# A change to a kernel

A Trainium2 kernel in raw Bass. Each change is traced through the code before it is run; then its result is given, and at the end why.

## The inputs

From the reference program:

~~~python
kernel_name = 'mk_recurrent_d1_jaxref_r8_1856e0'
~~~

The reference program's inputs, by name, type and shape:

~~~text
L0_attn_x: float32 [2, 1024, 512]
L0_attn_w_qkv: float32 [1536, 512]
L0_attn_b_qkv: float32 [1536]
L0_attn_w_out: float32 [512, 512]
L0_attn_b_out: float32 [512]
L0_ffn_w_gate: float32 [8, 170, 64]
L0_ffn_w_up: float32 [8, 170, 64]
L0_ffn_w_down: float32 [8, 64, 170]
~~~

## The kernel

This version passes the check below. Parts that the changes do not touch are left out, as marked.

~~~python
import concourse.bass as bass
from concourse import mybir
from contextlib import ExitStack
B, S, D, H = 2, 1024, 512, 32
HD = D // H
T = B * S
P = 128
KT = D // P
CH = 512
NCH = T // CH
TT = CH // P
OC = 8
HO, DO = 1366 // OC, D // OC
HID = OC * HO
HT = -(-HID // P)
GRP = HO // 2
EPS = 1e-5
TRIPLES = [(1, 2, 3), (1, 4, 5), (1, 7, 6), (2, 4, 6), (2, 5, 7), (3, 4, 7), (3, 6, 5)]
QH = 4
# ... lines 20 to 23 left out
ROWS_MAX = ROWS_QK + 3
ROWS_ALL = ROWS_MAX + 2
HALF = P // 2
# ... lines 27 to 32 left out
W_BOUND = 2.0 ** 15
W_LARGEST = 2.0 ** 14
A_SCALE = 2.0 ** -7
# ... lines 36 to 54 left out
NQK = 2 * KT
TILES = NQK + TT
LN_STEPS = 4 + 4 + 1 + 4 + 4
NSIG = 3
RING = 6
NWT = 4 * KT
# ... lines 61 to 79 left out
ROWS_AT = 5
# ... lines 81 to 89 left out
NST = len(STEPS)
COLS = [sum(w for _, _, w in blocks) for _, blocks in STEPS]
DIAG = [n for n, (c, blocks) in enumerate(STEPS) if blocks[0][0] >= 4 * c]
ENDS = [max(n for n, st in enumerate(STEPS) if st[0] == c) for c in range(S // CH)]
# ... lines 94 to 100 stand in the diff
KT_EARLY = KT - 1
PIECES = 12
PROJ_BANKS = [4, 5, 7] * 2 + [4, 5, 0, 1, 2, 3, 7, 4, 5, 6]
FCH = [2, 3, 0, 1]
# ... lines 105 to 108 left out
def position(u, i):
    if u == 0:
        at = i - (i > ROWS_AT)
        return at, at % MRING
# ... lines 113 to 153 left out
def program(nc, x, w_qkv, b_qkv, w_out, b_out, w_gate, w_up, w_down, alibi, out):
    f32, bf16, f16, i32 = mybir.dt.float32, mybir.dt.bfloat16, mybir.dt.float16, mybir.dt.int32
    ALU, ACT, AX = mybir.AluOpType, mybir.ActivationFunctionType, mybir.AxisListType
# ... lines 157 to 163 left out
    o_scr = nc.dram_tensor("o_scr", [B, 2, NQ, P, CH], f32, kind="Internal").ap()
    r_scr = nc.dram_tensor("r_scr", [B, 2, NQ, QH, CH], f32, kind="Internal").ap()
# ... lines 166 to 168 left out
    with top:
        def alloc(stack, name, shape, dt):
            return stack.enter_context(nc.sbuf_tensor(name, shape, dt))
        def sem(name):
            return top.enter_context(nc.semaphore(name))
        psum = top.enter_context(nc.psum_tensor("psum", [P, 8, CH], f32))
        banks = [psum[:, i, :] for i in range(8)]
        identf = alloc(top, "identf", [P, P], f32)
# ... lines 177 to 181 left out
        ones = alloc(top, "ones", [P, P], f32)
        primer = alloc(top, "primer", [P, 16], f32)
        wscale = alloc(top, "wscale", [P, 4], f32)
# ... lines 185 to 189 left out
        OW = alloc(top, "OW", [P, 2, KT, D], f16)
# ... lines 191 to 202 left out
        at = [0]
# ... lines 204 to 206 left out
        MG = take(N_MG).bitcast(f16).rearrange("p (t w h) -> p t w h", t=KT, w=2)
        MD = take(N_MD).bitcast(f16).rearrange("p (t d) -> p t d", t=HT)
# ... lines 209 to 213 left out
        NG, ND = 2 * 2 * OC * DO, OC * HO
        GN = shared[0:GRP, 0:NG].rearrange("p (w g j d) -> p w g j d", w=2, g=2, j=OC)
        DN = shared[:, NG:NG + ND].rearrange("p (j d) -> p j d", j=OC)
# ... lines 217 to 219 left out
        one = ExitStack()
# ... lines 221 to 223 left out
        wslot = [(wnat, wroom)[i // 2][:, i % 2 * KT * D:(i % 2 + 1) * KT * D].rearrange("p (t d) -> p t d", t=KT) for i in range(4)]
        NMDN = OC // 2 * ND
        MDn = wnat[:, 0:NMDN // 2].bitcast(bf16).rearrange("p (k i d) -> p k i d", k=OC // 2, i=OC)
        TTs = wnat[:, NMDN // 2:NMDN // 2 + ND].bitcast(bf16).rearrange("p (w j o) -> p w j o", w=2, j=OC)
        dneg = MDn[:, 0]
        gneg = TTs[0:GRP, 1].rearrange("p j o -> p (j o)")[:, 0:NG // 2]
        qk_stage = [alloc(one, f"qk_stage{i}", [P, 2, CH], f16) for i in range(2)]
        rest = [alloc(one, f"rest{i}", [P, CH], f32) for i in range(2)]
        v_stage = [alloc(one, f"v_stage{i}", [P, D], f32) for i in range(2)]
# ... lines 233 to 238 left out
        newton = alloc(one, "newton", [P, 2, TT], f32)
        b_col = alloc(one, "b_col", [P, 3 * KT], f32)
        bs_col = alloc(one, "bs_col", [P, NQK], f32)
        bv_row = alloc(one, "bv_row", [P, D], f32)
# ... lines 243 to 248 stand in the diff
        biased = alloc(one, "biased", [P, 4], f32)
        both = alloc(one, "both", [P, 2], f32)
        inverse = alloc(one, "inverse", [P, 2], f32)
        rounded = alloc(one, "rounded", [P, 2], f32)
# ... lines 253 to 258 left out
        dump = [QKs[i // 2][:, i % 2].rearrange("p h t -> p (h t)").bitcast(bf16) for i in range(4)]
# ... lines 260 to 264 left out
        bo_row = alloc(two, "bo_row", [P, D], f32)
        den = alloc(two, "den", [P, NCH, P], f32)
# ... lines 267 to 288 left out
        x_rows = [probs[j + 1] for j in range(NCH)]
        s_const = sem("s_const")
        x_tile_loaded = [sem(f"x_tile_loaded{i}") for i in range(TT)]
        x_loaded = sem("x_loaded")
        w0_loaded = [sem(f"w0_loaded{i}") for i in range(KT)]
        w_loaded = [sem(f"w_loaded{i}") for i in range(4)]
        ffn_loaded = sem("ffn_loaded")
# ... lines 296 to 300 left out
        xl_done = sem("xl_done")
        x_kept = [sem(f"x_kept{i}") for i in range(2)]
        squared = sem("squared")
        sum_done = sem("sum_done")
# ... lines 305 to 310 stand in the diff
        wl_done = sem("wl_done")
        asum_done = sem("asum_done")
        mean_ready = sem("mean_ready")
# ... lines 314 to 322 left out
        mdt_done = sem("mdt_done")
        md_done = sem("md_done")
        tile_done = sem("tile_done")
        evac_done = sem("evac_done")
# ... lines 327 to 330 left out
        f_filled = sem("f_filled")
# ... lines 332 to 338 left out
        x_rows_loaded = [sem(f"x_rows_loaded{i}") for i in range(NCH)]
# ... lines 340 to 359 left out
        num_loaded = [sem(f"num_loaded{i}") for i in range(NCH)]
        rec_loaded = [sem(f"rec_loaded{i}") for i in range(NCH)]
        num_late = [sem(f"num_late{i}") for i in range(NCH)]
        rec_late = [sem(f"rec_late{i}") for i in range(NCH)]
        tok_loaded = [sem(f"tok_loaded{i}") for i in range(NCH)]
# ... lines 365 to 373 left out
        last_done = sem("last_done")
        fin_stored = sem("fin_stored")
        NTT = 4
# ... lines 377 to 384 stand in the diff
        f_banks = [banks[i] for i in (6, 0, 2, 1, 3)]
# ... lines 386 to 402 stand in the diff
                return og, kt, W16[:, 0, kt, og * D:(og + 1) * D], W16[:, 1, kt, og * D:(og + 1) * D]
            return og, kt, OW[:, 0, kt, :], OW[:, 1, kt, :]
        def stack_uses(t):
            return (t // SLOTS + 1) * NLOAD * 16
# ... lines 407 to 418 stand in the diff
            def next_x(c):
                sp.wait_ge(xt_done, c * KT)
                sp.dma_start(xin[:], xf[c * CH:(c + 1) * CH, :].rearrange("(t p) d -> p t d", p=P)).then_inc(x_loaded, 16)
# ... lines 422 to 448 left out
            def store_gated(j, t):
                n = j * TT + t
                sp.wait_ge(f_evac, j * FTILES + 2 * HT + t + 1)
                rows = slice(FCH[j] * CH + t * P, FCH[j] * CH + (t + 1) * P)
                sp.dma_start(g_scr[rows, :], g_stage[n % 2]).then_inc(g_stored[n % 2], 16)
                sp.wait_ge(y_done, n + 1)
                sp.dma_start(y_scr[rows, :], y_stage[n % 2]).then_inc(y_stored[n % 2], 16)
            def x_again(j):
                c = FCH[j]
                sp.wait_ge(f_filled, (j - 2) * FTILES + 2 * HT)
                sp.wait_ge(x_kept[c], 16)
# ... lines 460 to 477 stand in the diff
                if c < 2:
                    sp.wait_ge(xl_done, c * KT + KT)
                    sp.dma_start(x_scr[c], X16[c][:].rearrange("p a k t -> p (a k t)")).then_inc(x_kept[c], 16)
                store_qkv(c)
                if c + 2 < NCH:
                    next_x(c + 2)
            sp.wait_ge(c_stored, 16)
            for i in range(2):
                sp.wait_ge(qk_stored[i], 16 + NCH * KT * 16)
                sp.wait_ge(v_stored[i], 16 + NCH * TT // 2 * 16)
# ... lines 488 to 492 left out
            sp.wait_ge(mg_done, OC)
# ... lines 494 to 497 left out
            def denominators(c, k0, k1):
                src = o_scr[c // 2, c % 2].rearrange("q (h x d) t -> x d (q h) t", x=2, d=HD)[1, 0]
                sp.dma_start(den[32 * k0:32 * k1, c, :], src[8 * k0:8 * k1].rearrange("n (a t) -> n a t", t=P)).then_inc(den_loaded, 16)
# ... lines 501 to 503 left out
            def reciprocals(c, k0, k1, signal):
                for kt in range(k0, k1):
                    src = r_scr[c // 2, c % 2, 2 * kt:2 * kt + 2].rearrange("u h t -> (u h) t").unsqueeze(1)
                    sp.dma_start(rec_of[c][kt], src.to_broadcast([2 * QH, HD, CH])).then_inc(signal, 16)
            def sums(c, k0, k1, signal):
                for kt in range(k0, k1):
                    src = o_scr[c // 2, c % 2, 2 * kt:2 * kt + 2].rearrange("u (h x d) t -> x (u h) d t", x=2, d=HD)
# ... lines 511 to 595 left out
        def _(pool):
# ... lines 597 to 612 left out
            for u in range(2):
                rows = slice(u * HALF, (u + 1) * HALF)
# ... lines 615 to 639 left out
            for c in range(2):
                pool.wait_ge(num_loaded[c], KT * 16)
                pool.wait_ge(rec_loaded[c], KT * 16)
                for kt in range(KT):
                    nc.gpsimd.tensor_tensor(num[c][:, kt, :], num[c][:, kt, :], rec_of[c][kt], ALU.mult).then_inc(att_done, 1)
# ... lines 645 to 651 left out
        def _(act):
# ... lines 653 to 655 left out
            def split_x(c, kt):
                if c >= 2 and kt == 0:
                    act.wait_ge(x_kept[c % 2], 16)
                act.wait_ge(xt_done, c * KT + kt + 1)
                nc.scalar.activation(X16[c % 2][:, 0, kt, :], banks[(SIDE_X[c] + kt) % 2], ACT.Identity, scale=X_SCALE).then_inc(xh_done, 1)
            def high_weight(n):
                og, kt, hi, _ = weight(n)
                act.wait_ge(scale_ready, og + 1)
                act.wait_ge(wt_done, n + 1)
                src = wt_bank(n) if n < 2 * KT else banks[SIDE_W[n] % 2]
# ... lines 666 to 672 stand in the diff
                src = banks[(SIDE_TERN + n) % 2].bitcast(bf16)[:, 0:OC * (GRP + 1)].rearrange("p (j g o) -> p j g o", g=2, o=GRP + 1)
                nc.scalar.activation(TTs[:, w, jq * (OC // 2):(jq + 1) * (OC // 2), :].rearrange("p j (g o) -> p j g o", g=2),
                                     src[:, :, :, 0:GRP], ACT.Identity).then_inc(tt_copied, 1)
            def place_down(i):
                for k in range(OC):
                    j, sign = OCT[k][i]
                    rows = slice(DO * (k % 2), DO * (k % 2 + 1))
                    nc.scalar.mul(MDn[rows, k // 2, i, :], dtern[rows, j, :], sign).then_inc(mdn_act, 1)
            def copy_down(m):
                rows = hidden_rows(m)
                act.wait_ge(mdt_done, m + 1)
                nc.scalar.activation(MD[0:rows, m, :], banks[(SIDE_DOWN + m) % 2][0:rows].bitcast(bf16)[:, 0:D], ACT.Identity).then_inc(md_done, 1)
            def sizes():
                act.wait_ge(ffn_loaded, 6 * 16)
                act.wait_ge(asum_done, 1)
                for w in range(2):
                    nc.scalar.activation(gtern[:, w].rearrange("p g j d -> p (g j d)"), GN[:, w].rearrange("p g j d -> p (g j d)"), ACT.Abs,
                                         accum_out=asum[0:GRP, w:w + 1]).then_inc(asum_done, 1)
                nc.scalar.activation(dtern[0:DO].rearrange("p j d -> p (j d)"), DN[0:DO].rearrange("p j d -> p (j d)"), ACT.Abs,
                                     accum_out=asum[0:DO, 2:3]).then_inc(asum_done, 1)
            def evacuate(c, m):
                act.wait_ge(tile_done, c * TILES + m + 1)
                act.wait_ge(q3_done, c * NQK + m + 1)
                nc.scalar.activation(rest[m % 2][:], ring_bank(c * TILES + m), ACT.Identity, bias=bs_col[:, m:m + 1], scale=QK_SCALE).then_inc(q1_done, 1)
# ... lines 697 to 718 stand in the diff
                    if c < 2 and 2 - c <= m < 2 - c + KT:
                        high_weight((2 + c) * KT + m - 2 + c)
                    if c == 2 and 1 <= m <= NTT:
                        copy_ternary(m - 1)
                    if c == 2 and m == NTT + 1:
                        act.wait_ge(tern_dn, 1)
                    if c == 2 and m > NTT:
# ... lines 726 to 744 stand in the diff
                act.wait_ge(pv_done, t * NST + n + 1)
                if t == 0 and pair == 0 and 1 <= n <= NCH:
                    act.wait_ge(y_done, n * TT)
                nc.scalar.activation(probs[n % PSLOTS][:, 2 * pair:2 * pair + 2, 0:COLS[n]], s_bank[pair][:, :, 0:COLS[n]],
# ... lines 749 to 753 left out
            def tangent(j, p):
# ... lines 755 to 762 left out
                if j * FSIG + t >= NSIG:
                    if t < NSIG:
                        act.wait_ge(f_evac, j * FTILES - NSIG + t + 1)
                    elif t < HT + NSIG:
# ... lines 767 to 769 left out
                nc.scalar.activation(hid[t % NSIG][0:n], f_bank(tile)[0:n], ACT.Tanh, scale=scale[0:n, 0:1]).then_inc(f_sig, 1)
            def high(j, t):
                n = hidden_rows(t)
# ... lines 773 to 778 stand in the diff
                    exponential(t, n, pair)
                    if pair == 1 and n == LAG - 2 and t > 0:
                        copy_out(t - 1, 1, ENDS[1])
# ... lines 782 to 793 left out
        def _(dve):
            scaled = [0]
            meant = [0]
            def link(ins, signal, count):
                count[0] += 1
                ins.then_inc(signal, 1)
                dve.wait_ge(signal, count[0])
            def normalise_x(c, stage):
                base = c * LN_STEPS
                if stage == 0:
                    if c:
                        dve.wait_ge(x_loaded, c * 16)
                    for t in range(TT):
                        if c == 0:
                            dve.wait_ge(x_tile_loaded[t], 16)
                        nc.vector.bn_stats(stats[:, t, :], xin[:, t, :]).then_inc(ln_step, 1)
                if stage == 1:
                    dve.wait_ge(ln_step, base + 4)
                    for t in range(TT):
                        nc.vector.bn_aggr(moments[:, t, :], stats[:, t, :]).then_inc(ln_step, 1)
                if stage == 2:
                    dve.wait_ge(ln_step, base + 8)
                    nc.vector.tensor_scalar(var_eps[:], moments[:, :, 1], EPS, None, ALU.add).then_inc(ln_step, 1)
                if stage == 3:
                    dve.wait_ge(std_done, c + 1)
                    nc.vector.reciprocal(rstd0[:], std[:]).then_inc(ln_step, 1)
                    dve.wait_ge(ln_step, base + 10)
                    nc.vector.tensor_tensor(newton[:, 0], var_eps[:], rstd0[:], ALU.mult).then_inc(ln_step, 1)
                    dve.wait_ge(ln_step, base + 11)
                    nc.vector.scalar_tensor_tensor(out=newton[:, 1], in0=newton[:, 0], scalar=-0.5, in1=rstd0[:],
                                                   op0=ALU.mult, op1=ALU.mult).then_inc(ln_step, 1)
                    dve.wait_ge(ln_step, base + 12)
                    nc.vector.scalar_tensor_tensor(out=rstd[:], in0=newton[:, 1], scalar=1.5, in1=rstd0[:],
                                                   op0=ALU.add, op1=ALU.mult).then_inc(ln_step, 1)
                if stage == 4:
                    dve.wait_ge(ln_step, base + 13)
                    for t in range(TT):
                        nc.vector.tensor_scalar(xin[:, t, :], xin[:, t, :], moments[:, t, 0:1], rstd[:, t:t + 1],
                                                ALU.subtract, ALU.mult).then_inc(ln_step, 1)
            def split_x(c, kt):
                dve.wait_ge(xh_done, c * KT + kt + 1)
                nc.vector.scalar_tensor_tensor(out=X16[c % 2][:, 1, kt, :], in0=banks[(SIDE_X[c] + kt) % 2], scalar=X_SCALE, in1=X16[c % 2][:, 0, kt, :],
                                               op0=ALU.mult, op1=ALU.subtract).then_inc(xl_done, 1)
            def low_weight(n):
                og, kt, hi, lo = weight(n)
                dve.wait_ge(wh_done, n + 1)
                src = wt_bank(n) if n < 2 * KT else banks[SIDE_W[n] % 2]
# ... lines 841 to 849 stand in the diff
                nc.vector.tensor_scalar(wscale[:, one].bitcast(i32), biased[:, one].bitcast(i32), EXPONENT, None, ALU.bitwise_and).then_inc(scale_ready, 1)
            def inverse_of(n, factor, out, signal):
                one = slice(n, n + 1)
# ... lines 853 to 865 stand in the diff
                inverse_of(0, 1.0 / INV_SCALE, exp_scale, (c_ready, 1))
            def value_scales():
                scale_of(2)
                dve.wait_ge(scale_ready, 3)
                link(nc.vector.tensor_scalar(bvs_row[:], bv_row[:], wscale[:, 2:3], X_SCALE, ALU.mult, ALU.mult), scale_step, scaled)
            def out_scales():
                scale_of(3)
                dve.wait_ge(scale_ready, 4)
                link(nc.vector.tensor_scalar(rounded[:, 1:2], wscale[:, 2:3], A_SCALE, None, ALU.mult), scale_step, scaled)
                link(nc.vector.tensor_tensor(both[:, 1:2], rounded[:, 1:2], wscale[:, 3:4], ALU.mult), scale_step, scaled)
                inverse_of(1, 1.0, out_scale, (scale_step, 1))
                scaled[0] += 1
            def ffn_scales():
                dve.wait_ge(mean_ready, 1)
                nc.vector.tensor_scalar(mean[:], banks[SIDE_MEAN % 2][:, 0:3], 1.0 / (OC * HO * DO), None, ALU.mult).then_inc(mean_read, 1)
                dve.wait_ge(mean_read, 1)
                nc.vector.tensor_scalar(half[:], mean[:], 0.5, None, ALU.mult)
                nc.vector.tensor_scalar(gate_half[:], mean[:, 0:1], 0.5 / X_SCALE, None, ALU.mult)
                link(nc.vector.tensor_tensor(gu_scale[:], mean[:, 0:1], mean[:, 1:2], ALU.mult), mean_step, meant)
                nc.vector.tensor_scalar(down_half[:], gu_scale[:], mean[:, 2:3], 0.5 / (X_SCALE * X_SCALE * H_SCALE), ALU.mult, ALU.mult).then_inc(mean_read, 1)
                link(nc.vector.tensor_scalar(nhalf[:], mean[:], -0.5, None, ALU.mult), mean_step, meant)
                dve.wait_ge(mean_read, 2)
                dve.wait_ge(scale_step, scaled[0])
                nc.vector.tensor_tensor(fin_scale[:], out_scale[:], down_half[:], ALU.mult).then_inc(fin_ready, 1)
# ... lines 890 to 901 left out
            def place_gate_up(k):
                for i in range(OC):
                    j, sign = OCT[k][i]
                    rows = slice(DO * (i % 2), DO * (i % 2 + 1))
                    last = nc.vector.tensor_scalar(MG[rows, i // 2, :, k * HO:(k + 1) * HO], TTs[rows, :, j, :], sign, None, ALU.mult)
                last.then_inc(mg_done, 1)
            def place_down(i):
                for k in range(OC):
                    j, sign = OCT[k][i]
                    rows = slice(DO * (k % 2), DO * (k % 2 + 1))
                    nc.vector.tensor_scalar(MDn[rows, k // 2, i, :], dtern[rows, j, :], sign, None, ALU.mult).then_inc(mdn_dve, 1)
            def third(c, m):
                dve.wait_ge(q1_done, c * NQK + m + 1)
                dve.wait_ge(qk_stored[m % 2], c * (KT * 16) + m // 2 * 16 + 16)
                nc.vector.tensor_copy(qk_stage[m % 2][:, 0, :], rest[m % 2][:]).then_inc(evac_done, 1)
            def values(c, t):
                dve.wait_ge(tile_done, c * TILES + NQK + t + 1)
                dve.wait_ge(v_stored[t % 2], c * (TT // 2 * 16) + t // 2 * 16 + 16)
                nc.vector.tensor_tensor(v_stage[t % 2][:].rearrange("p (q d h) -> p q h d", q=NQ, h=QH),
                                        ring_bank(c * TILES + NQK + t).rearrange("p (q h d) -> p q h d", q=NQ, h=QH),
                                        bvs_row[:].rearrange("p (q h d) -> p q h d", q=NQ, h=QH), ALU.add).then_inc(evac_done, 1)
# ... lines 923 to 942 stand in the diff
                    if c < 2 and 2 - c <= m < 2 - c + KT:
                        low_weight((2 + c) * KT + m - 2 + c)
                    if c == 1 and m == 6:
# ... lines 946 to 965 stand in the diff
                at, bank = position(t, i)
                s = t % 2
                dve.wait_ge(max_filled, at + 1)
                if i == ROWS_AT:
                    dve.wait_ge(m_stacked, t * 32)
                    nc.vector.tensor_copy(mrows[:], m_bank[bank][0:2 * QH * KB, 0:P // 2].bitcast(f16)).then_inc(max_read, 1)
# ... lines 972 to 974 left out
                if masked_tile(qb, k0, keys):
                    dve.wait_ge(s_const, CONSTS)
                    dve.wait_ge(max_read, at - 1 + MRING)
                    for hh in range(n):
                        cols = slice(hh * keys, (hh + 1) * keys)
                        last = nc.vector.tensor_tensor_reduce(out=mshown[at % 2][:, cols], in0=m_bank[bank][:, cols], in1=ahead[:, CH - keys:], scale=1.0,
                                                              scalar=LOWEST, op0=ALU.add, op1=ALU.max, accum_out=dst[:, hh, :])
                    last.then_inc(max_read, 1)
# ... lines 983 to 985 left out
            def parts(t):
# ... lines 987 to 993 left out
                nc.vector.tensor_scalar(high, found, -1.0 / M_SCALE, None, ALU.mult).then_inc(max_step, 1)
# ... lines 995 to 1026 left out
            def invert(c, k0, k1, loads):
                dve.wait_ge(den_loaded, loads * 16)
                rows = den[32 * k0:32 * k1, c, :]
# ... lines 1030 to 1085 left out
            for n in range(11, NCH * TT):
                finish(n)
        @block.tensor
        def _(pe):
            def side(k):
                if k >= 2:
                    pe.wait_ge(*SIDES[k - 2])
                return banks[k % 2]
            def transpose_x(c, kt):
                if kt == 0:
                    pe.wait_ge(ln_step, (c + 1) * LN_STEPS)
                bank = side(SIDE_X[c] + kt)
# ... lines 1098 to 1108 stand in the diff
                else:
                    bank = wt_bank(n)
                    if n > KT:
                        pe.wait_ge(wl_done, n - KT)
                for t in range(TT):
                    last = nc.tensor.transpose(bank[:, t * P:(t + 1) * P], wslot[og][:, t, kt * P:(kt + 1) * P], identf[:])
# ... lines 1115 to 1143 stand in the diff
                last.then_inc(tile_done, 1)
            def value(c, t):
                tok, cols = slice(t * P, (t + 1) * P), slice(2 * D, 3 * D)
                bank = ring_bank(c * TILES + NQK + t)
                if c == 0 and t == 0:
                    pe.wait_ge(wl_done, 3 * KT)
                free(c * TILES + NQK + t)
                for kt in range(KT):
                    nc.tensor.matmul(bank, X16[c % 2][:, 0, kt, tok], W16[:, 0, kt, cols], start=(kt == 0), stop=False)
                    nc.tensor.matmul(bank, X16[c % 2][:, 0, kt, tok], W16[:, 1, kt, cols], start=False, stop=False)
                    last = nc.tensor.matmul(bank, X16[c % 2][:, 1, kt, tok], W16[:, 0, kt, cols], start=False, stop=(kt == KT - 1))
                last.then_inc(tile_done, 1)
            def transpose_ternary(n):
                if n == 0:
                    pe.wait_ge(tern_gu, 2)
                w, jq = divmod(n, 2)
                dst = side(SIDE_TERN + n).bitcast(bf16)
                for jj in range(OC // 2):
                    for g in range(2):
                        at = (jj * 2 + g) * (GRP + 1)
                        for r in range(2):
                            last = nc.tensor.transpose(dst[DO * r:DO * (r + 1), at:at + GRP],
                                                       gtern[:, w, g, jq * (OC // 2) + jj, :], identb[0:GRP, 0:GRP])
                last.then_inc(tt_done, 1)
            mdn = MDn.rearrange("p k i d -> p k (i d)")
            def transpose_down(m):
                if m == 0:
                    pe.wait_ge(mdn_act, ACT_DOWN * OC)
                    pe.wait_ge(mdn_dve, (OC - ACT_DOWN) * OC)
                dst = side(SIDE_DOWN + m).bitcast(bf16)
                for k in range(OC // 2):
# ... lines 1175 to 1193 stand in the diff
                        transpose_weight((2 + c) * KT + m - 2 + c)
                    if c == 1 and m == 6:
                        pe.wait_ge(asum_done, 4)
                        nc.tensor.matmul(side(SIDE_MEAN)[:, 0:3], ones[:], asum[:], start=True, stop=True).then_inc(mean_ready, 1)
                    if c == 2 and 1 <= m <= NTT:
# ... lines 1199 to 1201 left out
                for t in range(TT):
                    value(c, t)
                    if c + 1 == NCH:
                        transpose_down(NQK - 1 + t)
                    elif t == 0:
                        transpose_x(c + 1, 0)
                        transpose_x(c + 1, 1)
                    elif t < TT - 1:
                        transpose_x(c + 1, t + 1)
            def fill_max(t, i):
                at, bank = position(t, i)
                s = t % SLOTS
                if i == 0:
                    if t == 0:
                        pe.wait_ge(q_ones, SLOTS * 2 * 16)
                        pe.wait_ge(evac_done, NCH * TILES)
                    pe.wait_ge(stacked[s], stack_uses(t))
                pe.wait_ge(max_read, at + 1)
# ... lines 1220 to 1227 left out
                rows = slice(u * HALF, u * HALF + ROWS_MAX)
                tile = m_bank[bank][:, 0:n * keys].rearrange("p (n k) -> p n k", n=n)
                for hh in range(n):
                    last = nc.tensor.matmul(tile[:, hh, :], Qs[s][rows, pair + hh, qb * P:(qb + 1) * P], Ks[s][rows, pair + hh, k0:k0 + keys],
                                            start=(hh == 0), stop=(hh == n - 1))
                last.then_inc(max_filled, 1)
            def scores(t, n, pair):
# ... lines 1235 to 1241 left out
                for kb, at, cols in blocks:
                    for u in range(2):
                        rows = slice(u * HALF, u * HALF + ROWS_ALL)
                        last = nc.tensor.matmul(s_bank[pair][:, u, at:at + cols], Ks[s][rows, pair, kb * P:(kb + 1) * P],
                                                Qs[s][rows, pair, (c + 1) * CH - cols:(c + 1) * CH], start=(at == 0), stop=n not in DIAG)
                if n in DIAG:
                    apart = max(blocks[-1][1] // P, 1)
                    for r in range(2):
                        for u in range(2):
                            half = slice(u * HALF, (u + 1) * HALF)
                            squares = s_bank[pair][:, u, :].rearrange("p (a q) -> p a q", q=P)[:, 0:(len(blocks) - 1) * apart + 1:apart, r * HALF:(r + 1) * HALF]
                            last = nc.tensor.matmul(squares, causal[half, r], unit[half, 0, 0:HALF].unsqueeze(1).to_broadcast([HALF, len(blocks), HALF]),
                                                    start=False, stop=(r == 1))
                last.then_inc(s_filled, 1)
            def products(t, n):
# ... lines 1257 to 1263 left out
                for kb, at, cols in blocks:
                    for h in range(QH):
                        last = nc.tensor.matmul(pv_bank[32 * h:32 * h + 32, CH - cols:CH], Vs[s][:, kb, h::QH],
                                                probs[n % PSLOTS][:, h, at:at + cols], start=(kb == 0), stop=(kb == 4 * c + 3))
                last.then_inc(pv_done, 1)
            def ffn(j, p):
                tile = j * FTILES + p
                bank = f_bank(tile)
# ... lines 1272 to 1278 stand in the diff
                    t, w = divmod(p, 2)
                    n = hidden_rows(t)
                    if p == 0 and j >= 2:
                        pe.wait_ge(x_back[j % 2], 16)
                    if j == 0:
                        pe.wait_ge(mg_done, (t * P + n - 1) // HO + 1)
                    for kt in range(KT):
                        wt = MG[:, kt, w, t * P:t * P + n]
                        nc.tensor.matmul(bank[0:n], wt, X16[j % 2][:, 0, kt, :], start=(kt == 0), stop=False)
                        last = nc.tensor.matmul(bank[0:n], wt, X16[j % 2][:, 1, kt, :], start=False, stop=(kt == KT - 1))
                else:
                    t = p - 2 * HT
                    tok = slice(t * P, (t + 1) * P)
                    if j == 0 and t == 0:
                        pe.wait_ge(md_done, HT)
                    for k in range(HT):
# ... lines 1295 to 1298 left out
                        last = nc.tensor.matmul(bank, HLs[0:n, k, tok], MD[0:n, k, :], start=False, stop=(k == HT - 1))
                last.then_inc(f_filled, 1)
            def project(n, k0, k1):
                c, t = divmod(n, TT)
                tok, bank = slice(t * P, (t + 1) * P), banks[PROJ_BANKS[n]]
# ... lines 1304 to 1316 left out
                for kt in range(k0, k1):
# ... lines 1318 to 1321 left out
                    last = nc.tensor.matmul(bank, low[:, kt, tok], OW[:, 0, kt, :], start=False, stop=(kt == KT - 1))
# ... lines 1323 to 1360 left out
~~~

## The check

Each version is built for the chip and then run in the instruction-level simulator with its race detector on. The run must end, and the outputs must be finite and agree with the reference within bounds. A version can fail by a data race, a semaphore race, a deadlock, NaN or inf, wrong values, a read of memory that it has not written, or a refusal by the build. The simulator fills memory that was never written with NaN and refuses most reads of bytes that still belong to an earlier tile. The race detector takes semaphore waits and drains, with what follows from them, as order. Queue order serves between TensorE's matmuls and transposes, except in the row-tile case below; on another engine it does not order a compute instruction's write after an earlier compute instruction's read, whatever the distance. It also counts as data races, when nothing orders them, two engines on one PSUM bank and 32-partition quadrant, reads included; two matmuls from different row tiles of one tiling mode into one bank and quadrant; and two Pool instructions in which different Q7 cores both read or both write the same 16 partitions, the cores being counted from each operand's start partition. A wait on an engine's compute instruction covers its earlier compute instructions. Most reads of SBUF or PSUM bytes last written under another tensor's name are refused, padding included.

## Change 1, to the kernel above

~~~diff
--- before.py
+++ after.py
@@ -94,7 +94,7 @@
 LEAD = 11
 LAG = 3
 PSLOTS = 5
-CONSTS = 15
+IDENTITY, CONSTS = 8, 15
 SUMS_AT, INVERT_AT = NQ + 1, NQ + 2
 RECIPROCALS_AT = [NQ + 3, NQ + 4]
 TOKENS_AT = [NQ + 4, NQ + 5]
@@ -243,6 +243,7 @@
         bvs_row = alloc(one, "bvs_row", [P, D], f32)
         wsum = alloc(one, "wsum", [P, 10], f32)
         bsquares = alloc(one, "bsquares", [P, 3 * KT], f32)
+        total = alloc(one, "total", [P, 4], f32)
         bound = alloc(one, "bound", [P, 4], f32)
         root = alloc(one, "root", [P, 4], f32)
         halved = alloc(one, "halved", [P, 4], f32)
@@ -305,6 +306,7 @@
         scale_step = sem("scale_step")
         scale_ready = sem("scale_ready")
         c_ready = sem("c_ready")
+        bias_ready = sem("bias_ready")
         c_stored = sem("c_stored")
         wt_done = sem("wt_done")
         wh_done = sem("wh_done")
@@ -377,8 +379,8 @@
         ACT_DOWN = 6
         NLOAD = 2 * (2 * 3 + 1) + 1
         MSTEP = 3
-        LN_AT = [2, 3, 4, 5, 6]
-        ROOT_AT = 4
+        LN_AT = [[2, 3, 4, 5, 6], [2, 3, 4, 5, 6], [1, 2, 2, 3, 4]]
+        ROOT_AT = [4, 4, 2]
         s_bank = [psum[:, 0:2, :], psum[:, 2:4, :]]
         m_bank = [banks[4], banks[5], banks[7]]
         pv_bank = banks[6]
@@ -386,17 +388,18 @@
         def f_bank(tile):
             return f_banks[tile % FRING]
         def ring_bank(g):
-            return banks[2 + (g + 3) % RING]
+            return banks[(7, 5, 6, 2, 3, 4)[g % RING]]
         def wt_bank(n):
             return banks[(2, 3, 4, 5, 6, 2, 3, 4)[n]]
-        SIDES = [(xl_done, kt + 1) for kt in range(KT)] + [(scale_ready, 3)] + [(wl_done, n + 1) for n in range(2 * KT, 3 * KT)]
+        SIDES = [(xl_done, kt + 1) for kt in range(KT)] + [(scale_ready, 2), (scale_ready, 3)] + [(wl_done, n + 1) for n in range(2 * KT, 3 * KT)]
         SIDES += [(xl_done, KT + kt + 1) for kt in range(KT)] + [(scale_ready, 4)] + [(wl_done, n + 1) for n in range(3 * KT, NWT)]
         SIDES += [(mean_read, 1)] + [(xl_done, 2 * KT + kt + 1) for kt in range(KT)] + [(tt_copied, n + 1) for n in range(NTT)]
         SIDES += [(xl_done, 3 * KT + kt + 1) for kt in range(KT)] + [(md_done, m + 1) for m in range(HT)]
-        SIDE_X = [0, 9, 19, 27]
-        SIDE_SUM = {2: 4, 3: 13}
-        SIDE_W = {n: (5 if n < 3 * KT else 14 - KT) + n - 2 * KT for n in range(2 * KT, NWT)}
-        SIDE_MEAN, SIDE_TERN, SIDE_DOWN = 18, 23, 31
+        SIDE_X = [0, 10, 20, 28]
+        SIDE_SUM = {1: 4, 2: 5, 3: 14}
+        SIDE_W = {n: (6 if n < 3 * KT else 15 - KT) + n - 2 * KT for n in range(2 * KT, NWT)}
+        SIDE_MEAN, SIDE_TERN, SIDE_DOWN = 19, 24, 32
+        SQUARES = [(0, KT + 1), (KT + 1, KT + 3), (KT + 3, KT + 5), (KT + 5, KT + 6)]
         def weight(n):
             og, kt = divmod(n, KT)
             if og < 3:
@@ -407,12 +410,24 @@
         block = top.enter_context(nc.Block())
         @block.sync
         def _(sp):
+            def load_gated(m):
+                if m < 4:
+                    w, g = divmod(m, 2)
+                    src = (w_gate, w_up)[w][:, g * GRP:(g + 1) * GRP, :].rearrange("j p d -> p j d")
+                    sp.dma_start(GN[:, w, g], src).then_inc(ffn_loaded, 16)
+                elif m < 6:
+                    rows = slice(DO * (m - 4), DO * (m - 3))
+                    sp.dma_start(DN[rows], w_down.rearrange("j o d -> o j d")).then_inc(ffn_loaded, 16)
+                elif m == 6:
+                    sp.dma_start(wslot[3], w_out.rearrange("(t p) d -> p t d", p=P)).then_inc(w_loaded[3], 16)
             def store_qkv(c):
                 for m in range(NQK):
                     scr = q_scr if m < KT else k_scr
                     sp.wait_ge(q3_done, c * NQK + m + 1 + 2)
                     sp.dma_start(scr[c // 2, :, (m % KT) * P:(m % KT + 1) * P, c % 2 * CH:(c % 2 + 1) * CH].rearrange("r p t -> p r t"),
                                  qk_stage[m % 2][:]).then_inc(qk_stored[m % 2], 16)
+                    if c == 0:
+                        load_gated(m)
                 for t in range(TT):
                     sp.wait_ge(evac_done, c * TILES + NQK + t + 1)
                     sp.dma_start(v_scr[c * CH + t * P:c * CH + (t + 1) * P, :], v_stage[t % 2][:]).then_inc(v_stored[t % 2], 16)
@@ -460,18 +475,11 @@
                 sp.dma_start(X16[c][:].rearrange("p a k t -> p (a k t)"), x_scr[c]).then_inc(x_back[c], 16)
             for t in range(TT):
                 sp.dma_start(xin[:, t, :], xf[t * P:(t + 1) * P, :]).then_inc(x_tile_loaded[t], 16)
-            for kt in range(KT):
-                sp.dma_start(wslot[0][:, :, kt * P:(kt + 1) * P], w_qkv[0:D, kt * P:(kt + 1) * P].rearrange("(t p) d -> p t d", p=P)
-                             ).then_inc(w0_loaded[kt], 16)
+            for t in range(TT):
+                sp.dma_start(wslot[0][:, t, :], w_qkv[t * P:(t + 1) * P, :]).then_inc(w0_loaded[t], 16)
             for og in range(1, 3):
                 sp.dma_start(wslot[og], w_qkv[og * D:(og + 1) * D, :].rearrange("(t p) d -> p t d", p=P)).then_inc(w_loaded[og], 16)
             next_x(1)
-            for w, src in enumerate((w_gate, w_up)):
-                for g in range(2):
-                    sp.dma_start(GN[:, w, g], src[:, g * GRP:(g + 1) * GRP, :].rearrange("j p d -> p j d")).then_inc(ffn_loaded, 16)
-            for r in range(2):
-                sp.dma_start(DN[DO * r:DO * (r + 1)], w_down.rearrange("j o d -> o j d")).then_inc(ffn_loaded, 16)
-            sp.dma_start(wslot[3], w_out.rearrange("(t p) d -> p t d", p=P)).then_inc(w_loaded[3], 16)
             sp.wait_ge(c_ready, 1)
             sp.dma_start(c_scr.rearrange("r p t -> (r p t)").rearrange("(a t) -> a t", a=P), c_rows[:]).then_inc(c_stored, 16)
             for c in range(NCH):
@@ -666,7 +674,7 @@
                 nc.scalar.activation(hi, src, ACT.Identity, scale=wscale[:, og:og + 1]).then_inc(wh_done, 1)
             def squares(og):
                 act.wait_ge(w_loaded[og], 16)
-                nc.scalar.activation(dump[og], wslot[og].rearrange("p t d -> p (t d)"), ACT.Square, accum_out=wsum[:, 3 + og:4 + og]).then_inc(squared, 1)
+                nc.scalar.activation(dump[og], wslot[og].rearrange("p t d -> p (t d)"), ACT.Square, accum_out=wsum[:, SQUARES[og][0]:SQUARES[og][0] + 1]).then_inc(squared, 1)
             def copy_ternary(n):
                 w, jq = divmod(n, 2)
                 act.wait_ge(tt_done, n + 1)
@@ -697,22 +705,19 @@
             root_of(0)
             for kt in range(KT):
                 act.wait_ge(w0_loaded[kt], 16)
-                nc.scalar.activation(dump[0][:, kt * D:(kt + 1) * D].rearrange("p (t d) -> p t d", t=KT), wslot[0][:, :, kt * P:(kt + 1) * P], ACT.Square,
-                                     accum_out=wsum[:, kt:kt + 1]).then_inc(squared, 1)
+                nc.scalar.activation(dump[0][:, kt * D:(kt + 1) * D], wslot[0][:, kt, :], ACT.Square, accum_out=wsum[:, kt:kt + 1]).then_inc(squared, 1)
             act.wait_ge(bias_loaded, 32)
             for i in range(3):
-                nc.scalar.activation(bsquares[:, i * KT:(i + 1) * KT], b_col[:, i * KT:(i + 1) * KT], ACT.Square, accum_out=wsum[:, 7 + i:8 + i]).then_inc(squared, 1)
-            split_x(0, 0)
-            split_x(0, 1)
+                at = SQUARES[i][1] - 1
+                nc.scalar.activation(bsquares[:, i * KT:(i + 1) * KT], b_col[:, i * KT:(i + 1) * KT], ACT.Square, accum_out=wsum[:, at:at + 1]).then_inc(squared, 1)
             for kt in range(KT):
                 high_weight(kt)
-                if kt < 2:
-                    split_x(0, 2 + kt)
+                split_x(0, kt)
             squares(1)
             for kt in range(KT):
                 high_weight(KT + kt)
             squares(2)
-            act.wait_ge(c_ready, 2)
+            act.wait_ge(bias_ready, 2)
             for c in range(NCH):
                 for m in range(NQK):
                     evacuate(c, m)
@@ -726,19 +731,19 @@
                         place_down(m - NTT - 1)
                     if c == 3 and m >= 2:
                         copy_down(m - 2)
-                    if m == ROOT_AT and c + 1 < NCH:
+                    if c + 1 < NCH and m == ROOT_AT[c]:
                         root_of(c + 1)
                 if c == 0:
                     squares(3)
                 for t in range(TT):
                     if c + 1 < NCH:
                         split_x(c + 1, t)
-                    if c == 2 and t < ACT_DOWN - 3:
-                        place_down(3 + t)
                     if c == 3:
                         copy_down(6 + t)
                 if c == 0:
                     sizes()
+                for i in range(3, ACT_DOWN if c == 2 else 3):
+                    place_down(i)
             copy_down(HT - 1)
             def exponential(t, n, pair):
                 act.wait_ge(s_filled, t * (2 * NST) + 2 * n + pair + 1)
@@ -773,6 +778,7 @@
                 act.wait_ge(f_evac, j * FTILES + 2 * t + 2)
                 nc.scalar.activation(HHs[0:n, t, :], hid[t % NSIG][0:n], ACT.Identity).then_inc(hh_done, 1)
             act.wait_ge(mean_read, 2)
+            act.wait_ge(c_ready, 2)
             for w in ORDER:
                 if w[0] == "scores":
                     t, n, pair = w[1:]
@@ -841,9 +847,10 @@
                 nc.vector.scalar_tensor_tensor(out=lo, in0=src, scalar=wscale[:, og:og + 1], in1=hi, op0=ALU.mult, op1=ALU.subtract).then_inc(wl_done, 1)
             def scale_of(og):
                 dve.wait_ge(sum_done, og + 1)
-                src = banks[7] if og < 2 else banks[SIDE_SUM[og] % 2]
+                src = banks[SIDE_SUM[og] % 2] if og else banks[7]
                 one = slice(og, og + 1)
-                link(nc.vector.tensor_scalar(bound[:, one], src[:, one], W_BOUND ** -2, W_LARGEST ** -2, ALU.mult, ALU.max), scale_step, scaled)
+                link(nc.vector.tensor_reduce(total[:, one], src[:, 0:SQUARES[og][1] - SQUARES[og][0]], AX.X, ALU.add), scale_step, scaled)
+                link(nc.vector.tensor_scalar(bound[:, one], total[:, one], W_BOUND ** -2, W_LARGEST ** -2, ALU.mult, ALU.max), scale_step, scaled)
                 link(nc.vector.reciprocal(root[:, one], bound[:, one]), scale_step, scaled)
                 link(nc.vector.tensor_scalar(halved[:, one].bitcast(i32), root[:, one].bitcast(i32), 1, None, ALU.logical_shift_right), scale_step, scaled)
                 link(nc.vector.tensor_scalar(biased[:, one].bitcast(i32), halved[:, one].bitcast(i32), HALF_BIAS, None, ALU.add), scale_step, scaled)
@@ -853,13 +860,12 @@
                 link(nc.vector.reciprocal(inverse[:, one], both[:, one]), scale_step, scaled)
                 link(nc.vector.tensor_scalar(rounded[:, one], inverse[:, one], ROUND_UP * factor, None, ALU.mult), scale_step, scaled)
                 nc.vector.tensor_scalar(out[:].bitcast(i32), rounded[:, one].bitcast(i32), EXPONENT, None, ALU.bitwise_and).then_inc(*signal)
-            def query_key_scales():
-                for i in range(2):
-                    if i:
-                        scale_of(1)
-                    dve.wait_ge(scale_ready, i + 1)
-                    link(nc.vector.tensor_scalar(bs_col[:, KT * i:KT * (i + 1)], b_col[:, KT * i:KT * (i + 1)], wscale[:, i:i + 1], A_SCALE,
-                                                 ALU.mult, ALU.mult), scale_step, scaled)
+            def bias_scales(i):
+                scale_of(i)
+                dve.wait_ge(scale_ready, i + 1)
+                nc.vector.tensor_scalar(bs_col[:, KT * i:KT * (i + 1)], b_col[:, KT * i:KT * (i + 1)], wscale[:, i:i + 1], A_SCALE,
+                                        ALU.mult, ALU.mult).then_inc(bias_ready, 1)
+            def score_scales():
                 link(nc.vector.tensor_scalar(rounded[:, 1:2], wscale[:, 0:1], A_SCALE * A_SCALE, None, ALU.mult), scale_step, scaled)
                 link(nc.vector.tensor_tensor(both[:, 0:1], rounded[:, 1:2], wscale[:, 1:2], ALU.mult), scale_step, scaled)
                 nc.vector.tensor_scalar(c_rows[:], ones[:, 0:c_rows.shape[-1]], both[:, 0:1], None, ALU.mult).then_inc(c_ready, 1)
@@ -923,20 +929,18 @@
             nc.vector.memset(asum[:], 0.0).then_inc(asum_done, 1)
             for stage in range(5):
                 normalise_x(0, stage)
-            scale_of(0)
-            split_x(0, 0)
-            split_x(0, 1)
+            bias_scales(0)
             for kt in range(KT):
                 low_weight(kt)
-                if kt < 2:
-                    split_x(0, 2 + kt)
-            query_key_scales()
+                split_x(0, kt)
+            bias_scales(1)
             for kt in range(KT):
                 low_weight(KT + kt)
+            score_scales()
             for c in range(NCH):
                 for m in range(NQK):
                     third(c, m)
-                    if c == 0 and m == 1:
+                    if c == 0 and m == 2:
                         value_scales()
                     if c == 1 and m == 0:
                         out_scales()
@@ -946,20 +950,24 @@
                         ffn_scales()
                     if c == 2 and m == 0:
                         ternary_down()
-                    if c == 2 and m in (1, 2):
-                        place_down(OC - 3 + m)
-                    if c == 2 and m == NTT + 1:
+                    if c == 2 and m in (3, 5):
+                        place_down(OC - 2 + m // 5)
+                    if c == 2 and m == 6:
                         dve.wait_ge(tt_copied, NTT)
-                    if c == 2 and m > NTT:
-                        place_gate_up(m - NTT - 1)
-                    if c == 3 and m < OC - 3:
-                        place_gate_up(3 + m)
-                    if c + 1 < NCH and m in LN_AT:
-                        normalise_x(c + 1, LN_AT.index(m))
+                    if c == 2 and m >= 6:
+                        place_gate_up(m - 6)
+                    if c == 3 and m < OC - 2:
+                        place_gate_up(2 + m)
+                    if c + 1 < NCH:
+                        for stage in range(5):
+                            if LN_AT[c][stage] == m:
+                                normalise_x(c + 1, stage)
                 for t in range(TT):
                     values(c, t)
-                    if c + 1 < NCH:
-                        split_x(c + 1, t)
+                    if c + 1 < NCH and t == 0:
+                        split_x(c + 1, 0)
+                    if c + 1 < NCH and t < TT - 1:
+                        split_x(c + 1, t + 1)
                     if c == 1 and t < 2:
                         ternary_gate_up(t)
             def read_max(t, i):
@@ -1098,11 +1106,16 @@
                 for t in range(TT):
                     last = nc.tensor.transpose(bank[:, t * P:(t + 1) * P], xin[:, t, kt * P:(kt + 1) * P], identf[:])
                 last.then_inc(xt_done, 1)
+            def first_weights():
+                for t in range(TT):
+                    pe.wait_ge(w0_loaded[t], 16)
+                    for kt in range(KT):
+                        last = nc.tensor.transpose(wt_bank(kt)[:, t * P:(t + 1) * P], wslot[0][:, t, kt * P:(kt + 1) * P], identf[:])
+                        if t == TT - 1:
+                            last.then_inc(wt_done, 1)
             def transpose_weight(n):
                 og, kt, _, _ = weight(n)
-                if og == 0:
-                    pe.wait_ge(w0_loaded[kt], 16)
-                elif kt == 0:
+                if kt == 0:
                     pe.wait_ge(w_loaded[og], 16)
                 if n >= 2 * KT:
                     bank = side(SIDE_W[n])
@@ -1115,29 +1128,28 @@
                 last.then_inc(wt_done, 1)
             def sum_squares(og):
                 pe.wait_ge(squared, 7 + og)
-                if og == 1:
-                    pe.wait_ge(scale_ready, 1)
-                bank = banks[7] if og < 2 else side(SIDE_SUM[og])
-                columns = [(0, 1, 2, 3, 7), (4, 8), (5, 9), (6,)][og]
-                for i in columns:
-                    last = nc.tensor.matmul(bank[:, og:og + 1], ones[:], wsum[:, i:i + 1], start=(i == columns[0]), stop=(i == columns[-1]))
-                last.then_inc(sum_done, 1)
+                bank = side(SIDE_SUM[og]) if og else banks[7]
+                c0, c1 = SQUARES[og]
+                nc.tensor.matmul(bank[:, 0:c1 - c0], ones[:], wsum[:, c0:c1], start=True, stop=True).then_inc(sum_done, 1)
             def free(g):
                 if g >= RING:
                     pe.wait_ge(evac_done, g - RING + 1)
-                elif g == 2:
-                    pe.wait_ge(scale_ready, 2)
+                elif g == 0:
+                    pe.wait_ge(scale_ready, 1)
                 else:
-                    pe.wait_ge(wl_done, (4, 5, 0, 6, 7, 8)[g])
+                    pe.wait_ge(wl_done, KT - 1 + g)
             def query_key(c, m):
                 cols = slice(m * P, (m + 1) * P)
                 bank = ring_bank(c * TILES + m)
-                if m == 0:
+                if m == 0 and c:
                     pe.wait_ge(xl_done, (c + 1) * KT)
                 if c == 0 and m == KT:
                     pe.wait_ge(wl_done, 2 * KT)
                 free(c * TILES + m)
                 for kt in range(KT):
+                    if c == 0 and m == 0:
+                        pe.wait_ge(wl_done, kt + 1)
+                        pe.wait_ge(xl_done, kt + 1)
                     nc.tensor.matmul(bank, W16[:, 0, kt, cols], X16[c % 2][:, 0, kt, :], start=(kt == 0), stop=False)
                     nc.tensor.matmul(bank, W16[:, 0, kt, cols], X16[c % 2][:, 1, kt, :], start=False, stop=False)
                     last = nc.tensor.matmul(bank, W16[:, 1, kt, cols], X16[c % 2][:, 0, kt, :], start=False, stop=(kt == KT - 1))
@@ -1175,19 +1187,22 @@
                     last = nc.tensor.transpose(dst[0:hidden_rows(m), k * P:(k + 1) * P],
                                                mdn[:, k, m * P:m * P + hidden_rows(m)], identb[:])
                 last.then_inc(mdt_done, 1)
-            pe.wait_ge(s_const, CONSTS)
-            for kt in range(KT):
-                transpose_weight(kt)
+            pe.wait_ge(s_const, IDENTITY)
+            first_weights()
             sum_squares(0)
             for kt in range(KT):
                 transpose_x(0, kt)
-            for kt in range(KT):
-                transpose_weight(KT + kt)
             for c in range(NCH):
                 for m in range(NQK):
                     query_key(c, m)
+                    if c == 0 and m == 0:
+                        pe.wait_ge(s_const, CONSTS)
+                        sum_squares(1)
                     if c == 0 and m < 2:
-                        sum_squares(1 + m)
+                        transpose_weight(KT + 2 * m)
+                        transpose_weight(KT + 2 * m + 1)
+                    if c == 0 and m == 2:
+                        sum_squares(2)
                     if c == 1 and m == 0:
                         sum_squares(3)
                     if c < 2 and 2 - c <= m < 2 - c + KT:
@@ -1272,7 +1287,7 @@
                 if tile >= FRING:
                     pe.wait_ge(f_evac, tile - FRING + 1)
                 elif tile in (0, 2, 4):
-                    pe.wait_ge(evac_done, NCH * TILES - (4, 0, 2, 0, 1)[tile])
+                    pe.wait_ge(evac_done, NCH * TILES - (3, 0, 2, 0, 1)[tile])
                 else:
                     pe.wait_ge(md_done, HT - 1 + (tile == 3))
                 if p < 2 * HT:
~~~

### Trace

1. Hunks in order.
 - `IDENTITY, CONSTS = 8, 15`: a new, earlier semaphore threshold.
 - New SBUF tile `total` [P,4], and new semaphore `bias_ready`.
 - `LN_AT` and `ROOT_AT` become per chunk.
 - `ring_bank` becomes (7,5,6,2,3,4). `SIDES` gains `(scale_ready, 2)`; the `SIDE_*` numbers move, and `SQUARES` is new.
 - SP: FFN and w_out loads move into `store_qkv(0)`; W0 loads go by row tile.
 - ACT: `wsum` columns, order of `split_x`, wait on `bias_ready`, placement of `place_down`, later `c_ready` wait.
 - DVE: `scale_of` reduces several columns; `bias_scales`/`score_scales` replace `query_key_scales`; `place_down`, `place_gate_up`, LN and `split_x` are rescheduled.
 - PE: `first_weights`, `sum_squares` as one matmul, `free`, `query_key` waits, order of the second weight group.
 - FFN: the `evac_done` constant of tile 0 goes from 4 to 3.

2. Do the `wsum` columns match? With KT=4, `SQUARES` is (0,5),(5,7),(7,9),(9,10). W0 fills columns 0-3, `squares(1)` 5, `squares(2)` 7, `squares(3)` 9; biases fill `SQUARES[i][1]-1` = 4, 6, 8. Each range is filled once. `squared` reaches 7 after four W0 parts and three biases, then 8, 9, 10, matching `pe.wait_ge(squared, 7 + og)`. `total` is written by `tensor_reduce` under `link` before `bound` reads it. The numbers hold.

3. Does the first ring trip respect earlier tenants? Banks by g: 0→7, 1→5, 2→6, 3→2, 4→3, 5→4. `wt_bank` puts weights 0-3 in 2,3,4,5 and weights 4-7 in 6,2,3,4. Bank 7 holds the sum of og 0, which `scale_of(0)` reads; g=0 waits `scale_ready` 1. For g=1..5, `wl_done >= 3+g` is 4,5,6,7,8. Bank 5 needs weight 3 (4), bank 6 weight 4 (5), bank 2 weight 5 (6), bank 3 weight 6 (7), bank 4 weight 7 (8). All are exact.

4. Can the start deadlock? PE order: `first_weights`, sum 0, x transposes, `query_key(0,0)`, sum 1, weights 4,5, `query_key(0,1)`, weights 6,7, `query_key(0,2)`, sum 2. ACT and DVE both go weight kt, then x kt, which meets the PE's per-kt waits `wl_done kt+1` and `xl_done kt+1`. DVE `bias_scales(1)` needs `sum_done` 2, which comes after `query_key(0,0)`; that needs only low weights 0-3 and x 0-3. `query_key(0,1)` needs `wl_done` 4, already met. `query_key(0,2)` needs 5, available from weight 4. `value_scales` at m=2 needs `sum_done` 3, issued right after `query_key(0,2)`, and `squares(2)` precedes the evacuations on ACT. No cycle.

5. Are the side numbers consistent? SIDES indices: xl 0-3, scale 4,5, weights 6-9, xl 10-13, scale 14, weights 15-18, mean 19, xl 20-23, ternary 24-27, xl 28-31, down 32-42. `SIDE_X`=[0,10,20,28], `SIDE_SUM`={4,5,14}, `SIDE_W[8]`=6, `SIDE_W[12]`=15, mean 19, ternary 24, down 32. Each `side(k)` waits for the reader of k-2, and PE issues them in rising order. Within the side ring this is right. The number of entries before the down transposes grew by one, though, so every later use of banks 0 and 1 has swapped parity; that matters where the FFN takes those banks over.

6. Who hands banks 0-3 and 6 to the FFN? `f_banks` is banks 6,0,2,1,3. Evacuations total 4*12=48; g=42..47 sit in banks 7,5,6,2,3,4. Tile 0 (bank 6, g=44) needs 45 = 48-3; tile 2 (bank 2, g=45) needs 46 = 48-2; tile 4 (bank 3, g=46) needs 47 = 48-1. The tuple (3,0,2,0,1) gives these. Tiles 1 and 3 wait `pe.wait_ge(md_done, HT - 1 + (tile == 3))`, unchanged. HT = ceil(1360/128) = 11, so tile 1 (bank 0) waits for 10 and tile 3 (bank 1) for 11.

7. Which bank holds the last down transpose? `banks[(SIDE_DOWN + m) % 2]`: with SIDE_DOWN=31, m=9 was 40 → bank 0 and m=10 was 41 → bank 1, which fits 10 for bank 0 and 11 for bank 1. With 32, m=9 is 41 → bank 1 and m=10 is 42 → bank 0. So bank 0 needs `md_done` 11, but tile 1 waits for 10.

8. Does anything else order `copy_down(10)` before FFN tile 1? ACT reads bank 0 in the final `copy_down(HT - 1)` after `mdt_done` 11 and increments `md_done` to 11. PE's last side work is `transpose_down(10)` after `value(3,3)`. FFN tile 0's printed waits are `evac_done` 45 (DVE) and `mg_done` 1 (DVE). Tile 1 adds `md_done` 10, which ACT raises at `copy_down(9)`, an earlier instruction. `md_done` HT is awaited only from p = 22 on.
   Could attention work come first and bring ACT past that copy? `exponential` for t=0, n>=1 waits on `y_done`, an FFN product; the scores share banks 0-3 with the FFN, so the FFN leads there. `fill_max` waits on `evac_done` 48, stacks and DVE reads, none of them signalled by the last copy. ORDER is left out, but no printed wait on that path covers the copy. The PE matmul writing bank 0 and the ACT read of bank 0 rows 0:80 are unordered. The Trainium skill's PSUM page says such a pair on one bank and quadrant is a collision that hardware does not arbitrate.

9. Remaining places, briefly. `place_down` on DVE takes i=6 at m=3 and 7 at m=5, ACT 0-5: complete, 48+16 counts. `place_gate_up` covers 0,1 then 2-7. `LN_AT[2]` runs stages 1 and 2 both at m=2; stage 3 at m=3 follows `root_of(3)` at ACT m=2, no cycle. FFN loads finish before `sizes`, which waits 6*16; w_out uses `load_gated(6)` before `squares(3)`. Whether `ones` is among the first eight constants stands in left-out lines, so `sum_squares(0)` after `IDENTITY` cannot be judged.

10. Weighing: start-up, scales and schedules close by their counts. The one exposed defect is the parity swap at the FFN hand-over, where tile 1's threshold is one short; it gives an unordered PE write against an ACT read of PSUM bank 0. The detector works on ordering, so it should report this whatever the timing. The forecast is a data race.

Verdict before the run: it fails with a data race (chance of passing: 6 in 100).

### Result

The version failed with a data race.

~~~text
PsumBankConflict: PSUM bank conflict (core 0): Activation READ(psum) and the earlier PE WRITE(psum) both use PSUM bank 0, partitions 0-31, and nothing orders them: the earlier instruction is PE instruction #833 and engine Activation is only synchronized with PE instructions through #817.
Prior Instruction I-6916 :  PE Matmult out=[dt.float32@psum_set:[[4096, 128], [1, 512]]] in=[dt.float16@X160_set+3584:[[4096, 128], [1, 512]], dt.float16@room_set+9520:[[32896, 128], [1, 128]]] start_tensor_calc=False stop_tensor_calc=True tile_size=(128, 128) tile_position=(0, 0)  update:S[f_filled]++1
Current Instruction I-1284 : ACT Activation wait:S[mdt_done]>=11 out=[dt.float16@room_set+16000:[[32896, 80], [1, 512]]] in=[dt.bfloat16@psum_set:[[8192, 80], [1, 512]], 0, 1, 0] func=ActivationFunctionType.Identity  update:S[md_done]++1
~~~

## Trying a fix

Steps 7 and 8 found this fault: PE #833 is the `f_filled` matmul of FFN tile 1 in bank 0, and the Activation read with `mdt_done` >= 11 is `copy_down(10)`. The repair is to exchange the thresholds: `md_done` 11 for tile 1, 10 for tile 3.

~~~diff
--- before.py
+++ after.py
@@ -1290,5 +1290,5 @@
                     pe.wait_ge(evac_done, NCH * TILES - (3, 0, 2, 0, 1)[tile])
                 else:
-                    pe.wait_ge(md_done, HT - 1 + (tile == 3))
+                    pe.wait_ge(md_done, HT - 1 + (tile == 1))
                 if p < 2 * HT:
                     t, w = divmod(p, 2)
~~~

Tile 1 now waits for `md_done` 11, the count `copy_down(10)` raises after reading bank 0; tile 3 needs 10 for bank 1 and comes later. PE has issued all down transposes by then, and the last copy awaits no FFN result, so no cycle arises. The remaining risk is a second fault behind the first, above all whether `ones` is among the `IDENTITY` constants that `sum_squares(0)` awaits. Chance of passing: 85 in 100.

The patched version passed the check.

The pass confirms that the exchanged thresholds close the reported conflict. It is a cure, though the patched version was not run on a chip. Tile 3's wait for 10 is already covered by tile 1's wait for 11. The bank order in `f_banks` is another place where the mend might be made. The pass also shows no second fault behind this one.

## Why change 1 failed

The rule that decides is in the check: two engines on one PSUM bank and quadrant need an order. Before the change, the last two down transposes lay in banks 0 and 1, which matched `f_banks` and the thresholds 10 and 11. The Trainium skill's PSUM page says hardware does not arbitrate such a pair and wrong data can result. A chip could also lose the transposed weights before they are copied (not run).

The trace in hindsight. The forecast of a data race was right, and for the real cause. Steps 6 to 8 decided it: step 7 put m=10 on bank 0, step 6 gave tile 1 a wait of 10, and step 8 found nothing else ordering `copy_down(10)`. One clause of step 8 is false: in the failing version FFN tile 3 already waits for `md_done` 11, which is HT, so HT is not awaited only from p = 22 on. That wait comes after tile 1's matmuls, so the forecast stands. Step 8 left ORDER unseen, and the message confirmed that no order came from there.

Step 9 left open whether `ones` is filled within the first eight constants, in left-out lines. The patched version passes with the wait on `IDENTITY` unchanged, so in the simulator that doubt is settled.

To carry over. When an entry is inserted into a list whose index parity selects a PSUM bank, recompute which bank each last user holds, and check every later hand-over whose wait threshold was written for the old parity.
